# A change to a kernel

A Trainium2 kernel in raw Bass. Each change is traced through the code before it is run; then its result is given, and at the end why.

## The inputs

From the reference program:

~~~python
kernel_name = 'mk_hybrid_d1_jaxref_r8_a42d21'
~~~

The reference program's inputs, by name, type and shape:

~~~text
L0_attn_a_u: float32 [16, 256, 128]
L0_attn_a_W_in: float32 [548, 128]
L0_attn_a_conv_w: float32 [288, 1, 4]
L0_attn_a_conv_b: float32 [288]
L0_attn_a_dt_bias: float32 [4]
L0_attn_a_A_log: float32 [4]
L0_attn_a_D: float32 [4]
L0_attn_a_norm_w: float32 [256]
L0_attn_a_W_out: float32 [128, 256]
L0_attn_b_Win: float32 [512, 128]
L0_attn_b_A_log: float32 [256, 16]
L0_attn_b_WB: float32 [16, 128]
L0_attn_b_WC: float32 [16, 128]
L0_attn_b_Wdt: float32 [256, 128]
L0_attn_b_bdt: float32 [256]
L0_attn_b_dt_bias: float32 [256]
L0_attn_b_gamma: float32 [256]
L0_attn_b_beta: float32 [256]
L0_attn_b_Wout: float32 [128, 256]
L0_ffn_wqkv: float32 [2, 128, 1536]
L0_ffn_q_scale: float32 [2, 64]
L0_ffn_k_scale: float32 [2, 64]
L0_ffn_wo: float32 [2, 512, 128]
L0_ffn_ln_g: float32 [2, 128]
L0_ffn_ln_b: float32 [2, 128]
L0_ffn_w1: float32 [2, 128, 682]
L0_ffn_b1: float32 [2, 682]
L0_ffn_w2: float32 [2, 341, 128]
L0_ffn_b2: float32 [2, 128]
~~~

## The kernel

This version passes the check below. Parts that the changes do not touch are left out, as marked.

~~~python
import numpy as np
import concourse.bass as bass
from concourse import mybir
from contextlib import ExitStack
D, SEQ, BATCH = 128, 256, 16
NT = 2 * SEQ
PAIRS = BATCH // 2
NTOK = BATCH * SEQ
HEADS, DH, WINDOW, DEPTH = 8, 64, 64, 2
INNER = HEADS * DH
HID = 341
HID_TILES = [(0, 128), (128, 128), (256, HID - 256)]
DI = 256
NS = 16
# ... lines 15 to 29 left out
FIRST, N_FIRST = layout([
    ("ident", 128), ("mean128", 128), ("mean256", 128), ("ones", 128), ("le", 128), ("strict", 256),
# ... lines 32 to 35 left out
REST, N_REST = layout(
    [("rotary", 2 * 4 * DH)]
    + [(f"{name}{l}", n) for l in range(DEPTH) for name, n in LAYER]
    + [("b_win", 4 * 128), ("b_wbc", 32), ("b_wdt", 2 * 128), ("b_alog", 2 * NS), ("b_bdt", 2), ("b_dtb", 2),
       ("b_gamma", 2), ("b_beta", 2), ("b_wout", 2 * 128)])
BF, N_BF = layout([("ident16", 128), ("band", 384), ("causal", 384), ("sel", 32 * 128)])
def program(nc, x_in, first_in, rest_in, bf_in, out):
# ... lines 43 to 45 left out
    with ctx:
# ... lines 47 to 54 left out
        def F(name, a=0, b=None, p=128):
            at, n = FIRST[name]
            return first[0:p, at + a:at + (n if b is None else b)]
        def W(name, a=0, b=None, p0=0, p=128):
            at, n = REST[name]
            return rest[p0:p, at + a:at + (n if b is None else b)]
# ... lines 61 to 66 left out
        def shared(phase, shape):
            at = used.get(phase, 0)
            n = int(np.prod(shape[1:]))
            used[phase] = at + n
            assert used[phase] <= ARENA
            a = arena[0:shape[0], at:at + n]
            if len(shape) == 3:
                a = a.rearrange("p (a b) -> p a b", a=shape[1])
            if len(shape) == 4:
                a = a.rearrange("p (a b c) -> p a b c", a=shape[1], b=shape[2])
            return a
        psum = ctx.enter_context(nc.psum_tensor("psum", [128, 8, 512], f32))
        bank = [psum[:, k, :] for k in range(8)]
        STAT = bank[7]
        XC = sb("XC", [128, NT])
        CEN = sb("CEN", [128, NT])
        LSQ = sb("LSQ", [128, NT])
        LLOG = LRS = LSQ
        LRS2 = sb("LRS2", [128, NT])
        CEN2 = sb("CEN2", [128, NT])
        LSQ2 = sb("LSQ2", [128, NT])
# ... lines 88 to 95 left out
        def ln_pe(pe, n, src):
            pe.wait_ge(ln_in, n + 1)
            nc.tensor.matmul(STAT, F("mean128"), src, start=True, stop=True).then_inc(ln_mean, 1)
            pe.wait_ge(ln_sq, n + 1)
            nc.tensor.matmul(STAT, F("mean128"), LSQ[:, :], start=True, stop=True).then_inc(ln_var, 1)
        def ln_act(act, n):
# ... lines 102 to 104 left out
            nc.scalar.activation(LLOG[:, :], STAT, ACT.Ln, bias=eps_col[:, :]).then_inc(ln_log, 1)
            act.wait_ge(ln_log, n + 1)
            nc.scalar.activation(LRS[:, :], LLOG[:, :], ACT.Exp, scale=-0.5).then_inc(ln_rs, 1)
        def ln_dve(dve, n, src, dst):
            dve.wait_ge(ln_mean, n + 1)
            nc.vector.tensor_tensor(CEN[:, :], src, STAT, ALU.subtract).then_inc(ln_cen, 1)
            dve.wait_ge(ln_rs, n + 1)
            dve.wait_ge(ln_cen, n + 1)
            nc.vector.tensor_tensor(dst, pair(CEN), pair(LRS), ALU.mult).then_inc(ln_out, 1)
# ... lines 114 to 120 left out
        sg_bias = sb("sg_bias", [128, 2 * NS])
        th_bias = sb("th_bias", [128, 2 * NS])
# ... lines 123 to 134 left out
        XN = sb("XN", [128, 2, SEQ + CONV - 1])
        ZS = shared("ssd", [128, 2, NT])
        Y = shared("ssd", [128, 2, NT])
        YS = shared("ssd", [128, 2, NT])
        used["mamba"] = used["ssd"]
        XA = shared("ssd", [128, 2, NT])
        BA = shared("ssd", [NS, NT])
        CA = shared("ssd", [NS, NT])
# ... lines 143 to 145 left out
        LM = shared("ssd", [128, 2, 384])
        MM = shared("ssd", [128, 2, 384])
        XT = shared("ssd", [128, 4, DI])
# ... lines 149 to 173 left out
        R = shared("layers", [128, NTOK])
        QKT = [shared("layers", [128, 8, NT]) for _ in range(2)]
        VT = [shared("layers", [128, 4, INNER]) for _ in range(2)]
        OT = shared("layers", [128, 4, NT])
        HA = sb("HA", [128, NT])
        HF = sb("HF", [128, NT])
        HN = sb("HN", [128, NT])
        SQN = shared("layers", [128, 2, INNER])
        CQ = shared("layers", [128, 2, INNER])
# ... lines 183 to 190 left out
        PT = shared("layers", [128, 2, 384])
        GE = shared("layers", [128, 3, NT])
        S_BANK, P_BANK, O_BANK = (0, 1), 2, 4
        QK_BANK = (5, 6)
        V_BANK = bank[3]
        HID_BANK = ((V_BANK, STAT, V_BANK), (STAT, V_BANK, STAT))
# ... lines 197 to 201 left out
        f_ptp = sem("f_ptp")
        f_pta = sem("f_pta")
        f_ptd = sem("f_ptd")
        f_pv = sem("f_pv")
        f_oe = sem("f_oe")
        f_at = sem("f_at")
        f_r1 = sem("f_r1")
        f_g = sem("f_g")
        f_ge = sem("f_ge")
        f_a = sem("f_a")
        f_ga = sem("f_ga")
        f_ff = sem("f_ff")
        f_r2 = sem("f_r2")
        f_x = sem("f_x")
        f_h = sem("f_h")
        f_pj = sem("f_pj")
        f_sq = sem("f_sq")
        f_ss = sem("f_ss")
        f_sl = sem("f_sl")
        f_sr = sem("f_sr")
        f_sc = sem("f_sc")
        f_prod = sem("f_prod")
        f_rope = sem("f_rope")
        f_qk = sem("f_qk")
        f_xp = sem("f_xp")
        f_qkt = sem("f_qkt")
        f_vp = sem("f_vp")
        f_v = sem("f_v")
        class Norm:
            def __init__(self, tag):
                (self.ready, self.mean, self.cen, self.sq, self.var, self.log, self.rs, self.out) = (
                    sem(f"{tag}_{x}") for x in ("ready", "mean", "cen", "sq", "var", "log", "rs", "out"))
        inner, outer = Norm("fi"), Norm("fo")
        DEEP = 4
        XI = shared("mamba", [128, 2, NT])
        AV = shared("mamba", [128, 2, NT])
        WV = shared("mamba", [128, 2, NT])
        LV = shared("mamba", [128, 2, NT])
        PV = shared("mamba", [128, 2, NT])
        U = [shared("mamba", [128, 2, NT]) for _ in range(2)]
        LD = [shared("mamba", [128, 2, NT]) for _ in range(2)]
        BR = shared("mamba", [96, NT])
# ... lines 244 to 253 stand in the diff
        m_bb = sem("m_bb")
        m_bc = sem("m_bc")
        m_rg = sem("m_rg")
        m_ab = sem("m_ab")
        m_wu = sem("m_wu")
        m_vb = sem("m_vb")
        m_hs = sem("m_hs")
        m_pc = sem("m_pc")
        m_acc = sem("m_acc")
        m_in = sem("m_in")
        m_zp = sem("m_zp")
        m_zg = sem("m_zg")
        m_zs = sem("m_zs")
        m_vp = sem("m_vp")
        m_abs = sem("m_abs")
        m_exp = sem("m_exp")
        m_w = sem("m_w")
        m_lost = sem("m_lost")
        m_ln = sem("m_ln")
        m_max = sem("m_max")
        m_l1p = sem("m_l1p")
        m_dt = sem("m_dt")
        m_dc = sem("m_dc")
        m_ld = sem("m_ld")
        m_xp = sem("m_xp")
        m_xi = sem("m_xi")
        m_u = sem("m_u")
        m_bp = sem("m_bp")
        m_bs = sem("m_bs")
        m_bd = sem("m_bd")
        m_g = sem("m_g")
        m_mean = sem("m_mean")
        m_cen = sem("m_cen")
        m_sq = sem("m_sq")
        m_var = sem("m_var")
        m_log = sem("m_log")
        m_rs = sem("m_rs")
        m_n = sem("m_n")
        m_out = sem("m_out")
        m_x = sem("m_x")
        out_done = sem("out_done")
        block = ctx.enter_context(nc.Block())
        LN_A, LN_M = 0, PAIRS
        class Slot:
            def __init__(self, eng, ph, i, j, last=None):
                self.eng, self.ph, self.i, self.j = eng, ph, i, j
                last = j if last is None else last
                self.looped = not isinstance(i, int)
                self.post = 1 <= j and last <= SLOTS
                self.pre = -1 <= j and last <= SLOTS - 2
                self.outer = last + 2 < PAIRS
                self.last = last
            def has(self, m):
                return 0 <= self.j + m and self.last + m < SLOTS
            def side(self, m=0):
                return (self.j + m) % 2
            def layer(self, m):
                assert (self.j + m) // PAIRS == (self.last + m) // PAIRS
                return (self.j + m) // PAIRS
            def tokens(self, m):
                at = (self.j + m) % PAIRS * NT
                return bass.ds(self.i * (2 * NT) + at, NT) if self.looped else slice(at, at + NT)
            def wait(self, semaphore, per, n, slot=0):
                self.count(semaphore, 2 * per, per * (SLOTS * self.ph + self.j + slot) + n)
# ... lines 318 to 342 left out
        class Turn:
            def __init__(self, eng, i, j):
                self.eng, self.i, self.j = eng, i, j
                self.looped = not isinstance(i, int)
                self.states = 0 <= j < PAIRS
                self.before = 1 <= j
                self.after = j < PAIRS - 1
            def wait(self, semaphore, per, n, pair=0):
                const = per * (self.j + pair) + n
                if self.looped:
                    assert const > 0
                    self.eng.wait_ge(semaphore, self.i * (2 * per) + const)
                elif const > 0:
                    self.eng.wait_ge(semaphore, const)
            def tokens(self, m):
                at = (self.j + m) * NT
                return bass.ds(self.i * (2 * NT) + at, NT) if self.looped else slice(at, at + NT)
# ... lines 360 to 371 left out
        def _(sp_):
            sp_.dma_start(first[:, :], first_in).then_inc(in_first, 16)
            sp_.dma_start(X[:, :], x_in).then_inc(in_x, 16)
            sp_.dma_start(tabs16[:, :], bf_in).then_inc(in_first, 16)
            sp_.dma_start(rest[:, :], rest_in).then_inc(in_rest, 16)
            with sp_.Fori(0, PAIRS) as i:
                sp_.wait_ge(f_x, i + (PAIRS + 1))
                sp_.dma_start(out[:, bass.ds(i * NT, NT)], X[:, bass.ds(i * NT, NT)]).then_inc(out_done, 16)
            sp_.wait_ge(out_done, 16 * PAIRS)
        @block.gpsimd
        def _(pool):
            pool.wait_ge(in_first, 32)
            with pool.Fori(0, PAIRS) as i:
                pool.wait_ge(a_adt, i + 1)
                for q in range(8):
                    b, h = divmod(q, SSD_HEADS)
                    if q >= 2:
                        pool.wait_ge(a_seg, i * 8 + (q - 1))
                    a = adt[:, :].rearrange("p (b t h) -> p b t h", b=2, t=2)[:, b, :, h:h + 1]
                    nc.gpsimd.tensor_tensor(AM[:, q % 2, 0:2, :], F("strict").rearrange("p (t s) -> p t s", t=2),
                                            a.to_broadcast([128, 2, 128]), ALU.mult)
                    nc.gpsimd.tensor_tensor(AM[:, q % 2, 2, :], F("ones"), a[:, 1, :].to_broadcast([128, 128]),
                                            ALU.mult).then_inc(a_am, 1)
            def pool_slot(k):
                if k.outer:
                    if k.j > -2:
                        k.wait_pair(outer.cen, 1)
                    nc.gpsimd.tensor_copy(XC[:, :], X[:, k.tokens(2)]).then_inc(outer.ready, 1)
                if not k.pre:
                    return
                for n in range(8):
                    part = n % 2
                    k.wait(f_prod, 8, n + 1, slot=1)
                    nc.gpsimd.tensor_tensor(CQ[:, part, :], CQ[:, part, :], SQN[:, part, :], ALU.add).then_inc(f_rope, 1)
                    k.wait(f_rope, 8, n + 1, slot=1)
                    k.wait(f_sc, 8, n + 1, slot=1)
                    heads = CQ[:, part, :].rearrange("p (h d) -> p h d", d=DH)
                    nc.gpsimd.tensor_tensor(heads, heads, SC[:, part, :].unsqueeze(2).to_broadcast([128, HEADS, DH]),
                                            ALU.mult).then_inc(f_qk, 1)
            def layers_pool(ph):
                passes(pool, ph, pool_slot)
            pool.wait_ge(a_x, PAIRS)
            layers_pool(0)
            def pool_turn(t):
# ... lines 416 to 425 stand in the diff
                    if k == 23:
                        t.wait(m_ln, 1, 1, pair=1)
                        t.wait(m_lost, 1, 1, pair=1)
                        nc.gpsimd.tensor_tensor(LV[:, :, :], LV[:, :, :], AV[:, :, :], ALU.subtract).then_inc(m_l1p, 1)
                    if k == 25:
                        t.wait(m_l1p, 1, 1, pair=1)
                        t.wait(m_max, 2, 2, pair=1)
                        nc.gpsimd.tensor_tensor(LV[:, :, :], LV[:, :, :], PV[:, :, :], ALU.add).then_inc(m_dt, 1)
                    if k == 28:
                        t.wait(m_dt, 1, 1, pair=1)
                        t.wait(m_xi, 2, 2, pair=1)
                        t.wait(m_wu, STEPS, STEPS, pair=-1)
                        nc.gpsimd.tensor_tensor(U[(t.j + 1) % 2][:, :, :], LV[:, :, :], XI[:, :, :], ALU.mult).then_inc(m_u, 1)
            pairs(pool, pool_turn)
            pool.wait_ge(m_x, PAIRS)
            layers_pool(1)
        @block.tensor
        def _(pe):
            mm = nc.tensor.matmul
            pe.wait_ge(in_first, 32)
            pe.wait_ge(pre_a, 1)
            with pe.Fori(0, PAIRS) as i:
                ln_pe(pe, i + LN_A, XC[:, :])
                pe.wait_ge(ln_out, i + (LN_A + 1))
                for tt in range(4):
                    b, t = divmod(tt, 2)
                    last = mm(bank[5][:, 4 * tt:4 * tt + 4], XN[:, b, 3 + 128 * t:131 + 128 * t],
                              F("a_win", 544, 548), start=True, stop=True)
                last.then_inc(a_dt, 1)
                for k in range(2):
                    for c in range(CONV):
                        last = mm(bank[2 + k][:, :], convW[:, c, 128 * k:128 * k + 128], XN[:, :, c:c + SEQ],
                                  start=c == 0, stop=c == CONV - 1)
                    last.then_inc(a_z, 1)
                for k, dst in ((0, bank[4]), (1, bank[6])):
                    for c in range(CONV):
                        last = mm(dst[0:NS, :], convW[:, c, 256 + NS * k:256 + NS * (k + 1)], XN[:, :, c:c + SEQ],
                                  start=c == 0, stop=c == CONV - 1)
                    last.then_inc(a_z, 1)
                for k in range(2):
                    mm(bank[k][:, :], F("a_win", 128 * k, 128 * k + 128), XN[:, :, 3:3 + SEQ],
                       start=True, stop=True).then_inc(a_z, 1)
                pe.wait_ge(a_act, i * 6 + 4)
                for tt in range(4):
                    for k in range(2):
                        last = nc.tensor.transpose(bank[2 + tt // 2][:, 256 * (tt % 2) + 128 * k:256 * (tt % 2) + 128 * k + 128],
                                                   XA[:, k, 128 * tt:128 * tt + 128], F("ident"))
                    last.then_inc(a_xtp, 1)
                pe.wait_ge(a_act, i * 6 + 6)
                pe.wait_ge(a_xt, i * 4 + 4)
                def segsum(q):
# ... lines 477 to 481 left out
                    mm(seg[:, 0:128], AM[:, q % 2, 0, :], F("le"), start=False, stop=False)
                    mm(seg[:, 128:256], AM[:, q % 2, 0, :], F("ones"), start=False, stop=False)
                    mm(seg[:, 128:256], AM[:, q % 2, 2, :], F("le"), start=False, stop=False)
                    mm(seg[:, 256:384], AM[:, q % 2, 1, :], F("le"), start=False, stop=True).then_inc(a_seg, 1)
# ... lines 486 to 503 left out
                for k in range(2):
                    last = mm(STAT, F("mean256"), YS[:, k, :], start=k == 0, stop=k == 1)
                last.then_inc(a_ms, 1)
                pe.wait_ge(a_yn, i * 2 + 2)
                for k in range(2):
                    last = mm(STAT, F("a_wout", 128 * k, 128 * k + 128), Y[:, k, :], start=k == 0, stop=k == 1)
                last.then_inc(a_out, 1)
            pe.wait_ge(in_rest, 16)
            pe.wait_ge(a_x, PAIRS)
            for l in range(DEPTH):
                for g in range(2):
                    for m, (at, size) in enumerate(HID_TILES):
                        mm(bank[0][0:size, 8 * l + 3 * g + m:8 * l + 3 * g + m + 1],
                           W(f"w1{l}", HID * g + at, HID * g + at + size), W(f"lb{l}"), start=True, stop=True)
            for k in range(2):
                last = mm(bank[0][:, 16:17], W("b_wout", 128 * k, 128 * k + 128), W("b_beta", k, k + 1),
                          start=k == 0, stop=k == 1)
            last.then_inc(pre_ps, 1)
# ... lines 522 to 533 left out
            def flip(k, m, u):
                k.wait(f_p, 16, u + 1, slot=m)
                k.wait(f_pta if u % 2 else f_ptd, 8, (u + 1) // 2, slot=m)
                for c in range(3):
                    last = nc.tensor.transpose(bank[P_BANK][:, 128 * c:128 * c + 128],
                                               P[:, u % 2, 128 * c:128 * c + 128], F("ident"))
                last.then_inc(f_ptp, 1)
# ... lines 541 to 552 left out
            def out_projection(k, half):
# ... lines 554 to 558 left out
                for j in (2 * half, 2 * half + 1):
                    last = mm(STAT, W(f"wo{l}", 128 * j, 128 * j + 128), OT[:, j, :], start=j == 0, stop=j == 3)
                if half:
                    last.then_inc(f_at, 1)
            def inner_mean(k):
                k.wait(inner.ready, 1, 1, slot=-1)
                mm(STAT, F("mean128"), HF[:, :], start=True, stop=True).then_inc(inner.mean, 1)
            def inner_var(k):
                k.wait(inner.sq, 1, 1, slot=-1)
                mm(STAT, F("mean128"), LSQ[:, :], start=True, stop=True).then_inc(inner.var, 1)
            def hidden(k, half, m, done):
                at, size = HID_TILES[m]
                mm(HID_BANK[half][m][0:size, :], W(f"w1{k.layer(-1)}", half * HID + at, half * HID + at + size), HN[:, :],
                   start=True, stop=True).then_inc(done, 1)
            def gate_half(k, m):
                if m == 0:
                    k.wait(inner.out, 1, 1, slot=-1)
                elif m == 1:
# ... lines 577 to 589 left out
            def down_projection(k, m):
                size = HID_TILES[m][1]
                k.wait(f_ga, 3, max(m, 1) + 1, slot=-1)
                last = mm(STAT, W(f"w2{k.layer(-1)}", 128 * m, 128 * m + 128, p=size), GE[0:size, m, :],
                          start=m == 0, stop=m == 2)
                if m == 2:
                    last.then_inc(f_ff, 1)
            def outer_mean(k):
# ... lines 598 to 601 left out
                mm(STAT, F("mean128"), XC[:, :], start=True, stop=True).then_inc(outer.mean, 1)
            def outer_var(k):
                k.wait_pair(outer.sq, 2)
                mm(STAT, F("mean128"), LSQ2[:, :], start=True, stop=True).then_inc(outer.var, 1)
            def project(k, n):
# ... lines 607 to 610 left out
                mm(bank[QK_BANK[part]], HA[:, 128 * tt:128 * tt + 128],
                   W(f"wqkv{k.layer(1)}", INNER * part, INNER * part + INNER), start=True, stop=True).then_inc(f_pj, 1)
            def project_v(k, tt):
# ... lines 614 to 617 left out
                mm(V_BANK, HA[:, 128 * tt:128 * tt + 128], W(f"wqkv{k.layer(1)}", 2 * INNER, 3 * INNER),
                   start=True, stop=True).then_inc(f_vp, 1)
            def to_features(k, n):
                part = n % 2
                k.wait(f_qk, 8, n + 1, slot=1)
                for c in range(4):
                    last = nc.tensor.transpose(bank[QK_BANK[part]][:, 128 * c:128 * c + 128],
                                               CQ[:, part, 128 * c:128 * c + 128], F("ident"))
                last.then_inc(f_xp, 1)
            def pe_dense(k, h):
# ... lines 628 to 631 left out
                if k.post:
                    if h in (5, 6):
                        out_projection(k, h - 5)
                    elif h == 9:
                        inner_mean(k)
                    elif h == 13:
                        inner_var(k)
                    elif h == 17:
                        gate_half(k, 0)
                        gate_half(k, 1)
                    elif h == 18:
                        gate_half(k, 2)
                    elif h in (19, 20, 22):
                        other_half(k, (19, 20, 22).index(h))
                    elif h in (23, 24, 25):
                        down_projection(k, h - 23)
                if k.pre:
                    if item(h, 5) is not None:
                        to_features(k, item(h, 5))
                    if item(h, 0) is not None:
                        project(k, item(h, 0))
                    if h in (2, 8, 14, 27):
                        project_v(k, (2, 8, 14, 27).index(h))
            def pe_slot(k):
                for u in range(16):
                    if k.unit(u + 2):
                        scores(k, *k.unit(u + 2))
                    pe_dense(k, 2 * u)
                    if k.unit(u):
                        flip(k, *k.unit(u))
                    pe_dense(k, 2 * u + 1)
                    if k.unit(u - 1):
                        weigh(k, *k.unit(u - 1))
            def layers_pe(ph):
                passes(pe, ph, pe_slot)
            layers_pe(0)
            def spread(t, s, column, dst, done):
                mm(dst, T16("sel", 128 * column, 128 * column + 128, p=96), BS[t.j % 2][:, :],
                   start=True, stop=True).then_inc(done, 1)
            def spread_b(t, s):
                t.wait(m_vb, STEPS, 2 * s - 2)
                if s == 0:
                    t.wait(m_bs, 3, 3)
                spread(t, s, s, B_BANK[s % 2], m_bb)
# ... lines 676 to 700 stand in the diff
                else:
# ... lines 702 to 708 stand in the diff
                elif k == 14:
                    pe_wait_ln(t, ln_sq)
                    mm(SIDE, F("mean128"), LSQ[:, :], start=True, stop=True).then_inc(ln_var, 1)
                elif k == 18:
                    pe_wait_ln(t, ln_out)
                    t.wait(m_x, 1, 1, pair=-1)
                    for half, dst in enumerate((SIDE, STAT)):
                        mm(dst, W("b_wdt", 128 * half, 128 * half + 128), HN[:, :], start=True, stop=True).then_inc(m_vp, 1)
                elif k in (21, 22):
                    half = k - 21
                    t.wait(m_max, 2, half + 1, pair=1)
                    mm((SIDE, STAT)[half], W("b_win", 128 * half, 128 * half + 128), HN[:, :],
                       start=True, stop=True).then_inc(m_xp, 1)
                elif k == 24:
                    t.wait(m_xi, 2, 1, pair=1)
                    mm(SIDE[0:32, :], W("b_wbc"), HN[:, :], start=True, stop=True).then_inc(m_bp, 1)
            def pe_wait_ln(t, semaphore):
                t.wait(semaphore, 1, LN_M + 1, pair=1)
            def pe_turn(t):
                if t.states:
                    spread_b(t, 0)
                    spread_c(t, 0)
                    spread_b(t, 1)
# ... lines 732 to 740 stand in the diff
                    if t.before:
                        pe_ending(t, k)
                    if t.after:
                        pe_beginning(t, k)
                    if t.states:
# ... lines 746 to 752 stand in the diff
        def _(act):
            A = nc.scalar.activation
            EXP_LN = "natural_log_exp_and_others"
            nc.scalar.preload_act_table_set(EXP_LN)
            act.wait_ge(in_first, 32)
            A(a_exp[:, :], F("a_alog"), ACT.Exp).then_inc(pre_aexp, 1)
            act.wait_ge(pre_a, 1)
            with act.Fori(0, PAIRS) as i:
                nc.scalar.preload_act_table_set(EXP_LN)
                ln_act(act, i + LN_A)
                act.wait_ge(a_spd, i * 2 + 1)
                A(sp[:, 1, :], sp[:, 0, :], ACT.Abs).then_inc(a_sp, 1)
                act.wait_ge(a_sp, i * 3 + 1)
                A(sp[:, 2, :], sp[:, 1, :], ACT.Exp, scale=-1.0).then_inc(a_sp, 1)
                act.wait_ge(a_spd, i * 2 + 2)
                A(sp[:, 4, :], sp[:, 3, :], ACT.Ln).then_inc(a_sp, 1)
                for k in range(2):
                    act.wait_ge(a_z, i * 6 + (k + 1))
                    A(XA[:, k, :], bank[2 + k][:, :], ACT.Silu, bias=F("a_convb", k, k + 1)).then_inc(a_act, 1)
                for k, (dst, src) in enumerate(((BA, bank[4]), (CA, bank[6]))):
                    act.wait_ge(a_z, i * 6 + (k + 3))
                    A(dst[:, :], src[0:NS, :], ACT.Silu, bias=F("a_convb_bc", k, k + 1, p=NS)).then_inc(a_act, 1)
                for k in range(2):
                    act.wait_ge(a_z, i * 6 + (k + 5))
                    A(ZS[:, k, :], bank[k][:, :], ACT.Silu).then_inc(a_act, 1)
                nc.scalar.preload_act_table_set(EXP_LN)
                for q in range(8):
                    act.wait_ge(a_seg, i * 8 + (q + 1))
                    if q >= 2:
                        act.wait_ge(a_mm, i * 8 + (q - 1))
                    A(LM[:, q % 2, :], bank[q % 2][:, 0:384], ACT.Exp).then_inc(a_lm, 1)
                for k in range(2):
                    act.wait_ge(a_yg, i * 2 + (k + 1))
                    A(YS[:, k, :], Y[:, k, :], ACT.Square).then_inc(a_ysq, 1)
                act.wait_ge(a_ms, i + 1)
                A(LLOG[:, :], STAT, ACT.Ln, bias=eps_col[:, :]).then_inc(a_log, 1)
                act.wait_ge(a_log, i + 1)
                A(LRS[:, :], LLOG[:, :], ACT.Exp, scale=-0.5).then_inc(a_rs, 1)
            act.wait_ge(pre_b, 1)
            def exponentials(k, m, u):
                k.wait(f_nb, 16, u + 1, slot=m)
                k.wait(f_ptp, 16, u - 1, slot=m)
# ... lines 795 to 839 left out
            def act_dense(k, h):
# ... lines 841 to 846 left out
                if k.outer and h == 5:
                    inverse_root(outer, outer_at, STAT, LSQ2[:, :])
                if k.post and h == 12:
                    square_centred(inner, inner_at, CEN[:, :], LSQ[:, :])
                if k.post and h == 14:
                    inverse_root(inner, inner_at, STAT, LSQ[:, :])
# ... lines 853 to 878 left out
            def act_ending(t, k):
                if k == 7:
                    for half in range(2):
                        t.wait(m_cen, 2, half + 1, pair=-1)
                        A(YS[:, half, :], Y[:, half, :], ACT.Square).then_inc(m_sq, 1)
                elif k == 11:
                    nc.scalar.preload_act_table_set(EXP_LN)
                    t.wait(m_var, 1, 1, pair=-1)
                    A(LRS2[:, :], STAT, ACT.Ln, bias=eps_col[:, :]).then_inc(m_log, 1)
# ... lines 888 to 890 left out
            def act_beginning(t, k):
# ... lines 892 to 894 left out
                elif k == 17:
# ... lines 896 to 901 left out
                elif k == 21:
# ... lines 903 to 905 left out
                    for half in range(2):
                        t.wait(m_vp, 2, half + 1, pair=1)
                        A(AV[:, half, :], (SIDE, STAT)[half], ACT.Abs, bias=dt_bias_b[:, half:half + 1]).then_inc(m_abs, 1)
# ... lines 909 to 913 left out
                elif k in (24, 25):
                    half = k - 24
                    t.wait(m_xp, 2, half + 1, pair=1)
                    A(XI[:, half, :], (SIDE, STAT)[half], ACT.Copy).then_inc(m_xi, 1)
                elif k == 26:
                    t.wait(m_bp, 1, 1, pair=1)
                    t.wait(m_bc, NS, NS, pair=-1)
                    A(BS[(t.j + 1) % 2][0:32, :], SIDE[0:32, :], ACT.Copy).then_inc(m_bs, 1)
                elif k in (28, 30):
# ... lines 923 to 926 left out
                elif k == 31:
# ... lines 928 to 931 left out
            def act_turn(t):
                for k in range(STEPS):
                    if t.states:
                        c = NS * (k % 2) + k // 2
# ... lines 936 to 938 left out
                        t.wait(m_wu, STEPS, k + 1 - DEEP)
                        A(RG[:, k % DEEP, :], d, ACT.Sigmoid, bias=sg_bias[:, c:c + 1], scale=-1.0).then_inc(m_rg, 1)
                        t.wait(m_hs, 2 * STEPS, 2 * (k + 1 - DEEP))
                        A(AB[:, k % DEEP, :], d, ACT.Tanh, bias=th_bias[:, c:c + 1], scale=-0.5).then_inc(m_ab, 1)
                        if k in (6, 9):
                            half = k // 3 - 2
                            t.wait(m_zp, 2, half + 1)
                            t.wait(m_g, 2, 2, pair=-1)
# ... lines 947 to 955 left out
        def _(dve):
            v = nc.vector
            TT, TS, STT = v.tensor_tensor, v.tensor_scalar, v.scalar_tensor_tensor
# ... lines 959 to 967 left out
            for c in range(CONV):
                last = TT(convW[:, c, :], F("a_win", 256, 544), F("a_convw", 288 * c, 288 * c + 288), ALU.mult)
            for k in range(2):
                last = TS(F("a_wout", 128 * k, 128 * k + 128), F("a_wout", 128 * k, 128 * k + 128),
                          F("a_normw", k, k + 1), None, ALU.mult)
            last.then_inc(pre_a, 1)
            dve.wait_ge(in_x, 16)
            dve.wait_ge(pre_a, 1)
            with dve.Fori(0, PAIRS) as i:
                xs = X[:, bass.ds(i * NT, NT)]
# ... lines 978 to 981 left out
                TT(sp[:, 0, :], bank[5][:, 0:16], F("a_dtb"), ALU.add).then_inc(a_spd, 1)
# ... lines 983 to 990 left out
                TT(sp[:, 5, :], sp[:, 5, :], sp[:, 6, :], ALU.add)
                TT(sp[:, 4, :], sp[:, 4, :], sp[:, 6, :], ALU.add).then_inc(a_adt1, 1)
                dve.wait_ge(a_adt1, i * 7 + 3)
                v.reciprocal(sp[:, 7, :], sp[:, 5, :])
                TT(sp[:, 4, :], sp[:, 4, :], sp[:, 2, :], ALU.mult).then_inc(a_adt1, 1)
                dve.wait_ge(a_adt1, i * 7 + 4)
                TT(sp[:, 4, :], sp[:, 4, :], sp[:, 7, :], ALU.mult).then_inc(a_adt1, 1)
# ... lines 998 to 1000 left out
                STT(adt[:, :], sp[:, 8, :], -1.0, a_exp[:, :], ALU.mult, ALU.mult).then_inc(a_adt, 1)
                v.tensor_copy(sp[:, 9, :], sp[:, 8, :]).then_inc(a_adt1, 1)
                dve.wait_ge(a_adt1, i * 7 + 7)
                for tt in range(4):
                    dve.wait_ge(a_xtp, i * 4 + (2 * (tt // 2) + 2))
                    TT(XT[:, tt, :].rearrange("p (h d) -> p h d", h=SSD_HEADS),
                       bank[2 + tt // 2][:, 256 * (tt % 2):256 * (tt % 2) + 256].rearrange("p (h d) -> p h d", h=SSD_HEADS),
                       sp[:, 9, 4 * tt:4 * tt + 4].unsqueeze(2).to_broadcast([128, SSD_HEADS, DH]), ALU.mult).then_inc(a_xt, 1)
                dve.wait_ge(a_cb, i * 2 + 2)
                for q in range(8):
# ... lines 1011 to 1013 left out
                    TT(MM[:, q % 2, :], LM[:, q % 2, :], bank[4 + 2 * (q // 4)][:, 0:384], ALU.mult).then_inc(a_mm, 1)
                dve.wait_ge(a_y, i * 8 + 8)
                for k in range(2):
                    STT(Y[:, k, :], XA[:, k, :], F("a_d", k, k + 1), bank[2 + k][:, :], ALU.mult, ALU.add).then_inc(a_yd, 1)
                for k in range(2):
                    dve.wait_ge(a_yd, i * 2 + (k + 1))
                    TT(Y[:, k, :], Y[:, k, :], ZS[:, k, :], ALU.mult).then_inc(a_yg, 1)
                dve.wait_ge(a_rs, i + 1)
                for k in range(2):
                    dve.wait_ge(a_yg, i * 2 + (k + 1))
                    TT(Y[:, k, :], Y[:, k, :], LRS[:, :], ALU.mult).then_inc(a_yn, 1)
                dve.wait_ge(a_out, i + 1)
                TT(xs, xs, STAT, ALU.add).then_inc(a_x, 1)
            dve.wait_ge(in_rest, 16)
            dve.wait_ge(pre_ps, 1)
            for l in range(DEPTH):
                for g in range(2):
                    for m, (at, size) in enumerate(HID_TILES):
                        c = 3 * g + m
                        TT(b1f[0:size, l, c:c + 1], bank[0][0:size, 8 * l + c:8 * l + c + 1],
                           W(f"b1{l}", c, c + 1, p=size), ALU.add)
                TS(W(f"w1{l}"), W(f"w1{l}"), W(f"lg{l}"), None, ALU.mult)
                for t in range(2):
                    TT(tab[:, l, t, :, :].rearrange("p a d -> p (a d)"), W("rotary", 4 * DH * t, 4 * DH * t + 4 * DH),
                       W(f"qks{l}"), ALU.mult)
            v.tensor_copy(out_bias_b[:, :], bank[0][:, 16:17])
            for k in range(2):
                TS(W("b_wout", 128 * k, 128 * k + 128), W("b_wout", 128 * k, 128 * k + 128), W("b_gamma", k, k + 1),
                   None, ALU.mult)
            TT(dt_bias_b[:, :], W("b_bdt"), W("b_dtb"), ALU.add)
            TS(sg_bias[:, :], W("b_alog"), -1.0, float(np.log(2.0)), ALU.mult, ALU.add)
            TS(th_bias[:, :], W("b_alog"), -0.5, float(0.5 * np.log(2.0)), ALU.mult, ALU.add).then_inc(pre_b, 1)
            dve.wait_ge(pre_b, 1)
            dve.wait_ge(a_x, PAIRS)
            def shifted(src, dst, done):
                TS(dst[0:64, :], src[0:64, :], 1.0, None, ALU.mult)
                TS(dst[64:128, :].rearrange("p (b t) -> p b t", b=2)[:, :, 1:],
                   src[64:128, :].rearrange("p (b t) -> p b t", b=2)[:, :, 0:SEQ - 1], 1.0, None, ALU.mult).then_inc(done, 1)
# ... lines 1052 to 1056 left out
            def probabilities(k, m, u):
# ... lines 1058 to 1060 left out
                TS(P[:, u % 2, 64:256], P[:, u % 2, 64:256], RC[:, u % 2, 0:1], None, ALU.mult)
                TS(P[:, u % 2, 256:384], P[:, u % 2, 256:384], RC[:, u % 2, 1:2], None, ALU.mult).then_inc(f_p, 1)
# ... lines 1063 to 1066 left out
            def after_attention(k):
                r = R[:, k.tokens(-1)]
                k.wait(f_at, 1, 1, slot=-1)
                TT(r, r, STAT, ALU.add).then_inc(f_r1, 1)
                k.wait(f_r1, 1, 1, slot=-1)
                shifted(r, HF, inner.ready)
            def centre(norm, wait, src, mean, dst):
                wait(norm.mean)
                TT(dst, src, mean, ALU.subtract).then_inc(norm.cen, 1)
            def normalise(norm, wait, centred, root, dst):
                wait(norm.rs)
                wait(norm.cen)
                TT(dst, centred, root, ALU.mult).then_inc(norm.out, 1)
            def gated(k, m):
                size = HID_TILES[m][1]
                k.wait(f_a, 3, m + 1, slot=-1)
                STT(GE[0:size, m, :], HID_BANK[0][m][0:size, :], b1f[0:size, k.layer(-1), m:m + 1],
                    GE[0:size, m, :], ALU.add, ALU.mult).then_inc(f_ga, 1)
            def after_feed_forward(k):
                r = R[:, k.tokens(-1)]
                k.wait(f_ff, 1, 1, slot=-1)
                STT(r, STAT, W(f"b2{k.layer(-1)}"), r, ALU.add, ALU.add).then_inc(f_r2, 1)
                if k.layer(-1) == DEPTH - 1:
                    k.wait(f_r2, 1, 1, slot=-1)
                    xs = X[:, k.tokens(-1)]
                    TT(xs, xs, r, ALU.add).then_inc(f_x, 1)
# ... lines 1093 to 1100 left out
            def products(k, n):
# ... lines 1102 to 1107 left out
                TT(CQ[:, part, :].rearrange("p (h d) -> p h d", h=HEADS), bank[QK_BANK[part]].rearrange("p (h d) -> p h d", h=HEADS),
                   t[:, part, :].unsqueeze(1).to_broadcast([128, HEADS, DH]), ALU.mult)
                y = SQN[:, part, :].rearrange("p (h r d) -> p h r d", h=HEADS, r=2)
                for r in range(2):
                    sin = t[:, 2 + part, 32 * r:32 * r + 32].unsqueeze(1).to_broadcast([128, HEADS, 32])
                    last = TT(y[:, :, r, :], x[:, :, 1 - r, :], sin, ALU.mult)
                last.then_inc(f_prod, 1)
# ... lines 1115 to 1122 left out
            def dve_dense(k, h):
                def inner_at(semaphore):
                    k.wait(semaphore, 1, 1, slot=-1)
                def outer_at(semaphore):
                    k.wait_pair(semaphore, 2)
                if k.pre and h == 0:
                    begin_slot(k)
                if k.outer and h == 2:
                    centre(outer, outer_at, XC[:, :], STAT, CEN2[:, :])
                if k.outer and h == 7:
                    normalise(outer, outer_at, CEN2[:, :], LSQ2[:, :], R[:, k.tokens(2)])
                if k.post:
                    if h == 7:
                        after_attention(k)
                    elif h == 11:
                        centre(inner, inner_at, HF[:, :], STAT, CEN[:, :])
                    elif h == 16:
                        normalise(inner, inner_at, CEN[:, :], LSQ[:, :], HN[:, :])
                    elif h in (21, 22, 23):
                        gated(k, h - 21)
                    elif h == 27:
                        after_feed_forward(k)
                if k.pre:
                    if item(h, 2) is not None:
                        sums(k, item(h, 2))
                        products(k, item(h, 2))
                    if item(h, 4) is not None:
                        clipped(k, item(h, 4))
            def dve_slot(k):
                for u in range(16):
                    if k.unit(u + 2):
                        maxima(k, *k.unit(u + 2))
                    dve_dense(k, 2 * u)
                    if k.unit(u + 1):
                        probabilities(k, *k.unit(u + 1))
                    dve_dense(k, 2 * u + 1)
                    if u % 2 and k.unit(u):
                        flipped_dve(k, *k.unit(u))
            def layers_dve(ph):
                passes(dve, ph, dve_slot)
            layers_dve(0)
            dve.wait_ge(f_x, PAIRS)
            def times_b(t, k):
                if k % 2 == 0:
# ... lines 1167 to 1173 stand in the diff
                t.wait(m_pc, STEPS, k - 1)
                for b in range(2):
                    cols = slice(SEQ * b, SEQ * b + SEQ)
                    v.tensor_tensor_scan(HS[:, k % 2, cols], AB[:, k % DEEP, cols], VB[:, k % 2, cols], 0.0,
                                         ALU.mult, ALU.add).then_inc(m_hs, 1)
            def times_c(t, k):
# ... lines 1180 to 1187 stand in the diff
                    t.wait(m_zs, 2, k + 1, pair=-1)
                    TT(Y[:, k, :], ZS[:, k, :], ACC_BANK[k], ALU.mult).then_inc(m_g, 1)
                elif k in (3, 4):
                    half = k - 3
                    t.wait(m_mean, 1, 1, pair=-1)
                    t.wait(m_g, 2, half + 1, pair=-1)
                    TT(Y[:, half, :], Y[:, half, :], STAT, ALU.subtract).then_inc(m_cen, 1)
                elif k in (9, 10):
                    half = k - 9
# ... lines 1197 to 1203 stand in the diff
            def silu(t, half):
                t.wait(m_zg, 2, half + 1)
                TT(ZS[:, half, :], ZS[:, half, :], SIDE, ALU.mult).then_inc(m_zs, 1)
            def dve_beginning(t, k):
                if k == 7:
                    t.wait(ln_cen, 1, LN_M + 1)
                    TS(XC[:, :], X[:, t.tokens(1)], 1.0, None, ALU.mult).then_inc(m_in, 1)
                elif k == 12:
                    t.wait(ln_mean, 1, LN_M + 1, pair=1)
                    t.wait(m_in, 1, 1, pair=1)
                    TT(CEN[:, :], XC[:, :], SIDE, ALU.subtract).then_inc(ln_cen, 1)
                elif k == 16:
                    t.wait(ln_rs, 1, LN_M + 1, pair=1)
                    t.wait(ln_cen, 1, LN_M + 1, pair=1)
                    t.wait(m_bp, 1, 1)
                    t.wait(m_zp, 2, 2)
                    TT(HN[:, :], CEN[:, :], LRS[:, :], ALU.mult).then_inc(ln_out, 1)
                elif k == 19:
                    t.wait(m_exp, 1, 1, pair=1)
                    t.wait(m_ld, 1, 1)
                    TS(WV[:, :, :], AV[:, :, :], 1.0, None, ALU.add).then_inc(m_w, 1)
                elif k == 20:
                    for half in range(2):
                        TS(PV[:, half, :], (SIDE, STAT)[half], dt_bias_b[:, half:half + 1], 0.0,
                           ALU.add, ALU.max).then_inc(m_max, 1)
                elif k == 21:
                    t.wait(m_w, 1, 1, pair=1)
                    STT(AV[:, :, :], WV[:, :, :], -1.0, AV[:, :, :], ALU.add, ALU.subtract).then_inc(m_lost, 1)
                elif k in (25, 27):
                    part = (k - 25) // 2
                    bs = BS[(t.j + 1) % 2]
                    t.wait(m_bs, 3, part + 1, pair=1)
                    if part:
                        t.wait(m_bd, 2, 1, pair=1)
                    TT(BR[32 * part + 32:32 * part + 64, :], BR[32:64, :] if part else SIDE[0:32, :],
                       bs[32 * part:32 * part + 32, :], ALU.subtract).then_inc(m_bd, 1)
                elif k == 28:
                    t.wait(m_dt, 1, 1, pair=1)
                    t.wait(m_ln, 1, 1, pair=1)
                    TS(WV[:, :, :], LV[:, :, :], 1e-19, None, ALU.max).then_inc(m_dc, 1)
            def dve_turn(t):
                if t.states:
                    times_b(t, 0)
                    times_b(t, 1)
                    states(t, 0)
                for k in range(STEPS + 1):
                    if t.states:
                        if k >= 1:
                            times_c(t, k - 1)
                        if k + 2 < STEPS:
                            times_b(t, k + 2)
                        if k + 1 < STEPS:
                            states(t, k + 1)
                    if t.before:
                        dve_ending(t, k)
                    if t.states and k in (4, 7):
# ... lines 1260 to 1265 left out
def shape_tables():
# ... lines 1267 to 1270 left out
    half = np.arange(0, DH, 2, dtype=np.float32)
# ... lines 1272 to 1282 left out
    f = {"ident": np.eye(128, dtype=np.float32), "mean128": one / 128, "mean256": one / 256, "ones": one,
# ... lines 1284 to 1304 left out
def kernel(**inputs):
# ... lines 1306 to 1316 left out
    f.update({
        "a_win": A["W_in"].T, "a_convw": np.tile(A["conv_w"][:, 0, :].T.reshape(1, -1), (128, 1)),
        "a_convb": cols(A["conv_b"][:256, None], 2), "a_convb_bc": A["conv_b"][256:].reshape(2, NS).T,
# ... lines 1320 to 1333 left out
    r.update({
        "b_win": B["Win"].T, "b_wbc": np.concatenate([B["WB"], B["WC"]]).T, "b_wdt": B["Wdt"].T,
        "b_alog": cols(B["A_log"], 2), "b_bdt": cols(B["bdt"][:, None], 2), "b_dtb": cols(B["dt_bias"][:, None], 2),
        "b_gamma": cols(B["gamma"][:, None], 2), "b_beta": cols(B["beta"][:, None], 2), "b_wout": cols(B["Wout"].T, 2)})
# ... lines 1338 to 1346 left out
~~~

## The check

Each version is built for the chip and then run in the instruction-level simulator with its race detector on. The run must end, and the outputs must be finite and agree with the reference within bounds. A version can fail by a data race, a semaphore race, a deadlock, NaN or inf, wrong values, a read of memory that it has not written, or a refusal by the build. The simulator fills memory that was never written with NaN and refuses most reads of bytes that still belong to an earlier tile. The race detector takes semaphore waits and drains, with what follows from them, as order. Queue order serves between TensorE's matmuls and transposes, except in the row-tile case below; on another engine it does not order a compute instruction's write after an earlier compute instruction's read, whatever the distance. It also counts as data races, when nothing orders them, two engines on one PSUM bank and 32-partition quadrant, reads included; two matmuls from different row tiles of one tiling mode into one bank and quadrant; and two Pool instructions in which different Q7 cores both read or both write the same 16 partitions, the cores being counted from each operand's start partition. A wait on an engine's compute instruction covers its earlier compute instructions. Most reads of SBUF or PSUM bytes last written under another tensor's name are refused, padding included.

## Change 1, to the kernel above

~~~diff
--- before.py
+++ after.py
@@ -244,10 +244,10 @@
         BS = [sb(f"BS{k}", [96, NT], bf16) for k in range(2)]
         RG = shared("mamba", [128, DEEP, NT])
         AB = shared("mamba", [128, DEEP, NT])
-        WU = shared("mamba", [128, 2, NT])
+        WU = shared("mamba", [128, DEEP, NT])
         VB = shared("mamba", [128, 2, NT])
         HS = shared("mamba", [128, 2, NT])
-        PC = shared("mamba", [128, 2, NT])
+        PC = shared("mamba", [128, DEEP, NT])
         B_BANK, C_BANK, ACC_BANK = (bank[0], bank[2]), (bank[1], bank[3]), (bank[4], bank[5])
         SIDE = bank[6]
         STEPS = 2 * NS
@@ -416,10 +416,10 @@
                 for k in range(STEPS):
                     if t.states:
                         t.wait(m_rg, STEPS, k + 1)
-                        t.wait(m_vb, STEPS, k - 1)
+                        t.wait(m_vb, STEPS, k + 1 - DEEP)
                         if k == 0:
                             t.wait(m_u, 1, 1)
-                        nc.gpsimd.tensor_tensor(WU[:, k % 2, :], RG[:, k % DEEP, :], U[t.j % 2][:, k % 2, :],
+                        nc.gpsimd.tensor_tensor(WU[:, k % DEEP, :], RG[:, k % DEEP, :], U[t.j % 2][:, k % 2, :],
                                                 ALU.mult).then_inc(m_wu, 1)
                     if not t.after:
                         continue
@@ -676,25 +676,23 @@
             def spread_c(t, s):
                 t.wait(m_pc, STEPS, 2 * s - 2)
                 spread(t, s, NS + s, C_BANK[s % 2], m_bc)
-            def statistic(t, source, done):
-                for k in range(2):
-                    last = mm(STAT, F("mean256"), source[:, k, :], start=k == 0, stop=k == 1)
-                last.then_inc(done, 1)
+            def half_sum(k, weight, source, done):
+                last = mm(STAT, weight(k), source[:, k, :], start=k == 0, stop=k == 1)
+                if k:
+                    last.then_inc(done, 1)
             def pe_ending(t, k):
-                if k == 1:
-                    t.wait(m_g, 2, 2, pair=-1)
-                    if t.states:
+                if k in (1, 2):
+                    t.wait(m_g, 2, k, pair=-1)
+                    if t.states and k == 1:
                         t.wait(m_max, 2, 2)
                         t.wait(m_xi, 2, 2)
-                    statistic(t, Y, m_mean)
-                elif k == 6:
-                    t.wait(m_sq, 2, 2, pair=-1)
-                    statistic(t, YS, m_var)
-                elif k == 11:
-                    t.wait(m_n, 2, 2, pair=-1)
-                    for half in range(2):
-                        last = mm(STAT, W("b_wout", 128 * half, 128 * half + 128), Y[:, half, :], start=half == 0, stop=half == 1)
-                    last.then_inc(m_out, 1)
+                    half_sum(k - 1, lambda half: F("mean256"), Y, m_mean)
+                elif k in (6, 7):
+                    t.wait(m_sq, 2, k - 5, pair=-1)
+                    half_sum(k - 6, lambda half: F("mean256"), YS, m_var)
+                elif k in (11, 12):
+                    t.wait(m_n, 2, k - 10, pair=-1)
+                    half_sum(k - 11, lambda half: W("b_wout", 128 * half, 128 * half + 128), Y, m_out)
             def project_z(t, half):
                 if half == 0:
                     t.wait(m_bd, 2, 1)
@@ -702,7 +700,7 @@
                     t.wait(m_zs, 2, 1)
                 mm(SIDE, W("b_win", 256 + 128 * half, 384 + 128 * half), HN[:, :], start=True, stop=True).then_inc(m_zp, 1)
             def pe_beginning(t, k):
-                if k == 11:
+                if k == 10:
                     t.wait(m_in, 1, 1, pair=1)
                     t.wait(m_zs, 2, 2)
                     mm(SIDE, F("mean128"), XC[:, :], start=True, stop=True).then_inc(ln_mean, 1)
@@ -732,9 +730,9 @@
                     spread_c(t, 1)
                 for k in range(STEPS):
                     if t.states:
+                        if k % 2 == 0 and k // 2 + 2 < NS:
+                            spread_b(t, k // 2 + 2)
                         if k % 2 == 0 and 2 <= k < STEPS - 2:
-                            spread_b(t, k // 2 + 1)
-                        if k % 2 and 2 <= k < STEPS - 2:
                             spread_c(t, k // 2 + 1)
                         if k in (2, 5):
                             project_z(t, k // 3)
@@ -746,7 +744,7 @@
                         t.wait(m_pc, STEPS, k + 1)
                         if k < 2:
                             t.wait(m_g, 2, k + 1, pair=-1)
-                        mm(ACC_BANK[k % 2], F("ident"), PC[:, k % 2, :], start=k < 2, stop=k >= STEPS - 2).then_inc(m_acc, 1)
+                        mm(ACC_BANK[k % 2], F("ident"), PC[:, k % DEEP, :], start=k < 2, stop=k >= STEPS - 2).then_inc(m_acc, 1)
             pairs(pe, pe_turn)
             layers_pe(1)
         @block.scalar
@@ -1167,7 +1165,7 @@
                     t.wait(m_bb, NS, k // 2 + 1)
                 t.wait(m_wu, STEPS, k + 1)
                 t.wait(m_hs, 2 * STEPS, 2 * k - 2)
-                TT(VB[:, k % 2, :], WU[:, k % 2, :], B_BANK[k // 2 % 2], ALU.mult).then_inc(m_vb, 1)
+                TT(VB[:, k % 2, :], WU[:, k % DEEP, :], B_BANK[k // 2 % 2], ALU.mult).then_inc(m_vb, 1)
             def states(t, k):
                 t.wait(m_vb, STEPS, k + 1)
                 t.wait(m_ab, STEPS, k + 1)
@@ -1180,8 +1178,8 @@
                 if k % 2 == 0:
                     t.wait(m_bc, NS, k // 2 + 1)
                 t.wait(m_hs, 2 * STEPS, 2 * k + 2)
-                t.wait(m_acc, STEPS, k - 1)
-                TT(PC[:, k % 2, :], HS[:, k % 2, :], C_BANK[k // 2 % 2], ALU.mult).then_inc(m_pc, 1)
+                t.wait(m_acc, STEPS, k + 1 - DEEP)
+                TT(PC[:, k % DEEP, :], HS[:, k % 2, :], C_BANK[k // 2 % 2], ALU.mult).then_inc(m_pc, 1)
             def dve_ending(t, k):
                 if k in (0, 1):
                     t.wait(m_acc, STEPS, STEPS - 1 + k, pair=-1)
@@ -1197,7 +1195,7 @@
                     t.wait(m_rs, 1, 1, pair=-1)
                     t.wait(m_cen, 2, half + 1, pair=-1)
                     TT(Y[:, half, :], Y[:, half, :], LRS2[:, :], ALU.mult).then_inc(m_n, 1)
-                elif k == 13:
+                elif k == 15:
                     xs = X[:, t.tokens(-1)]
                     t.wait(m_out, 1, 1, pair=-1)
                     STT(xs, STAT, out_bias_b[:, :], xs, ALU.add, ALU.add).then_inc(m_x, 1)
~~~

### Trace

1. Diff, hunk by hunk.
   - Buffers: `WU` and `PC` go from 2 to `DEEP` = 4 slots in the "mamba" arena.
   - Pool: the write goes to `WU[:, k % DEEP, :]` and the `m_vb` wait falls from `k - 1` to `k + 1 - DEEP`.
   - PE `pe_ending`: `statistic` becomes `half_sum`, with one matmul into `STAT` (bank 7) at k = 1, 2, then 6, 7, then 11, 12. The waits on `m_g`, `m_sq` and `m_n` become per half.
   - PE `pe_beginning`: the `ln_mean` matmul into `SIDE` moves from k = 11 to 10.
   - PE `pe_turn`: `spread_b` runs one s further ahead and `spread_c` moves to even k. The accumulation reads `PC[:, k % DEEP, :]`.
   - DVE: `times_b` reads `WU[:, k % DEEP, :]`. `times_c` writes `PC[:, k % DEEP, :]` and waits `m_acc` at `k + 1 - DEEP`. The `m_x` update moves from k = 13 to 15.

2. Space. Printed "mamba" elements per partition are ZS, Y, YS 3072; XI to PV 5120; U and LD 4096; BR 512; RG and AB 4096; WU 2048; VB 1024; HS 1024; PC 2048. The sum is 23040, or 92160 bytes. The value of `ARENA` and lines 183 to 190 are left out, so the bound cannot be formed. The printed "layers" buffers alone come to 22784. No finding rests on this.

3. `WU` ring. Pool step k overwrites the slot that `times_b(k-4)` read. Its wait is `m_vb` >= 32j + k - 3, which is the count after `times_b(k-4)`. For k = 0 the slot was last read at step 28 of the turn before, and 32j - 3 = 32(j-1) + 29 is the count after step 28. For k = 31 the wait is 28, after step 27. DVE reads slot k%4 after `t.wait(m_wu, STEPS, k + 1)`. Since 32 is a multiple of 4, slots line up across turns. The looped assertion wants const > 0, and j >= 1 gives at least 29. ACT already uses the same form on `m_wu`.

4. `PC` ring. `times_c(k)` waits `m_acc` >= k - 3, after matmul k-4, the last reader of that slot. The matmul reads after `t.wait(m_pc, STEPS, k + 1)`. C-bank reuse still waits `m_pc` at 2s - 2, which covers both readers of s-2. This ring closes.

5. Spreads. `spread_b` runs at even k with s = k//2 + 2 < 16, so k = 0..26 gives s = 2..15, added to 0 and 1 before the loop. `spread_c` runs at k = 2..28 and gives s = 2..15. All 16 of each are issued. Overwriting `B_BANK[s % 2]` waits `m_vb` >= 2s - 2, after `times_b(2s-3)`, the last reader of s-2.
   Could the earlier issue deadlock? PE at even k waits `m_vb` >= k + 2, that is `times_b(k+1)`, which DVE issues in its iteration k-1. At k = 6 this is `times_b(7)` in DVE iteration 5. The preceding DVE work needs `times_c(4)`, whose `m_bc` count 3 came from `spread_c(2)` at PE k = 2, and the ending at iteration 3, whose `m_mean` comes from PE k = 2. PE at k = 2 needs `m_vb` 4 from DVE iteration 1 and `m_pc` 2 from iteration 2, and `m_g` 2 comes from iteration 1. No cycle appears there.

6. `half_sum` arithmetic. Half 0 has `start=True`, half 1 `stop=True`, and only half 1 increments. Between k = 1 and 2 the printed PE work writes B, C, ACC and SIDE banks, not `STAT`. The same holds for 6 to 7 and 11 to 12. The accumulation group is therefore not cleared between its halves, and the counts of `m_mean`, `m_var` and `m_out` stay one per pair.

7. `STAT` at k = 1. `m_max` and `m_xi` still guard the first half, so the earlier DVE and ACT reads of `STAT` precede it. The previous turn's `m_x` read precedes DVE's `m_g` increment on the same engine, and a wait covers earlier instructions. The next question is k = 6.

8. `STAT` at k = 6. Old code waited `m_sq` for 2 before any write of the variance. New code is `t.wait(m_sq, 2, k - 5, pair=-1)`, so half 0 waits for 1. Which reads of the mean does that cover?
   DVE reads at k = 3 and k = 4: `TT(Y[:, half, :], Y[:, half, :], STAT, ALU.subtract).then_inc(m_cen, 1)`. ACT at k = 7 runs `t.wait(m_cen, 2, half + 1, pair=-1)` then `Square`, incrementing `m_sq`. So `m_sq` count 1 follows only `m_cen` count 1, the half 0 subtraction. The half 1 subtraction, which reads `STAT`, is later in the DVE queue and is not implied.

9. Does something else order it in turns with states? At PE k = 6, `spread_b(t, 5)` comes before `pe_ending` and waits `m_vb` >= 8, that is `times_b(7)`. DVE issues that in iteration 5, after `dve_ending(t, 4)`. A wait covers the engine's earlier instructions, so the half 1 subtraction is done. Turns with states are safe.

10. The final turn. `self.states = 0 <= j < PAIRS` and `self.before = 1 <= j`; endings serve pair j-1, so pair 7 ends in the turn j = 8. `pairs` itself is left out, but only j = 8 can end the last pair. There `t.states` is false, and `t.after` is false too. PE therefore issues only the endings: `m_g` 1, matmul, `m_g` 2, matmul with `m_mean`, then the wait on `m_sq` for 1, and the variance matmul for half 0 with `start=True` into `STAT`. No spread or accumulation wait stands in between.
    With j = 8 the numbers are these: PE waits `m_sq` >= 15, and ACT's first square waits `m_cen` >= 15. DVE's half 1 subtraction raises `m_cen` to 16 and reads `STAT`. Nothing makes PE see 16 before it writes. DVE's own waits for half 1 are `m_mean` and `m_g`, both earlier events. The PE write and the DVE read of bank 7 are unordered. The Trainium skill's PSUM page names TensorE write against VectorE read in one bank and quadrant as a collision that needs a semaphore.

11. The remaining places. At k = 11 the wait `m_n` >= 1 follows `m_rs`, which follows ACT's read of the variance in `STAT`, so half 0 of the output is safe. At k = 10 `SIDE` waits `m_zs` 2 as before, and `m_in` comes from DVE k = 7. The `m_x` update at k = 15 precedes the next `STAT` writes at k = 18, which wait `m_x` through `t.wait(m_x, 1, 1, pair=-1)`.

12. Forecast. The rings, spreads and accumulation groups close. One fault remains and does not depend on the schedule: in the last turn the first variance matmul overwrites `STAT` with no order after the DVE half 1 subtraction that reads it. In time the subtraction probably ends first, so values could survive, but the detector judges by order. The arena bound is a small residual risk of a refusal. A data race on PSUM bank 7 is expected first.

Verdict before the run: it fails with a data race (chance of passing: 6 in 100).

### Result

The version failed with a data race.

~~~text
PsumBankConflict: PSUM bank conflict (core 0): PE WRITE(psum) and the earlier DVE READ(psum) both use PSUM bank 7, partitions 0-31, and nothing orders them: the earlier instruction is DVE instruction #3474 and engine PE is only synchronized with DVE instructions through #3473.
Prior Instruction I-21363 : DVE TensorTensor wait:S[m_g]>=16 out=[dt.float32@arena_set+1536:[[24832, 128], [1, 512]]] in=[dt.float32@arena_set+1536:[[24832, 128], [1, 512]], dt.float32@psum_set+3584:[[4096, 128], [1, 512]]] op=AluOpType.subtract  update:S[m_cen]++1
Current Instruction I-6421 :  PE Matmult wait:S[m_sq]>=15 out=[dt.float32@psum_set+3584:[[4096, 128], [1, 512]]] in=[dt.float32@arena_set+2048:[[24832, 128], [1, 512]], dt.float32@first_set+256:[[2892, 128], [1, 128]]] start_tensor_calc=True stop_tensor_calc=False tile_size=(128, 128) tile_position=(0, 0) 
~~~

## Trying a fix

Steps 8 to 10 found this. PE's `m_sq>=15` matmul overwrites bank 7; DVE #3474, waiting `m_g>=16`, is the half 1 subtraction, while PE is ordered only through #3473. The repair adds `m_cen` 2 before that write; both squares need not be awaited.

~~~diff
--- before.py
+++ after.py
@@ -689,4 +689,5 @@
                     half_sum(k - 1, lambda half: F("mean256"), Y, m_mean)
                 elif k in (6, 7):
+                    t.wait(m_cen, 2, 2, pair=-1)
                     t.wait(m_sq, 2, k - 5, pair=-1)
                     half_sum(k - 6, lambda half: F("mean256"), YS, m_var)
~~~

In turn j = 8 PE now waits `m_cen` >= 16 before the first variance matmul, so both subtractions have read `STAT`; the per-half `m_sq` waits stay. DVE raises that count after `m_mean`, which PE has already issued, so no cycle forms. `m_g` and `m_n` guard their own first halves. No buffer grows. The remaining risk is a hidden fault after this turn, chiefly where the second layers pass reuses the arena. Chance of passing: 88 in 100.

The patched version passed the check.

The pass confirms that the added wait closes the reported race and that no later fault the check can see was hidden, the second layers pass included; the patched version was not run on a chip. It cures the fault. At k = 7 the wait is redundant. It gives up only the unsafe overlap; waiting for both squares at k = 6 would also do, but takes back part of that split.

## Why change 1 failed

The deciding rule is in the check: accesses by two engines to one PSUM bank and quadrant, reads included, must be ordered by semaphore waits or drains, or by what follows from them. The Trainium skill's PSUM page adds that the hardware does not arbitrate, so a chip could collide if the two accesses overlap. Before the change, the wait for both squares protected these lines, since each square follows its own half's subtraction.

The trace in hindsight. Steps 8 to 10 decided it: the one-square wait, the cover from `spread_b`, and the turn without states.

The message gives the arena 24832 elements per partition, so step 2's 23040 fits, and the build reached the simulator. It also bears out the j = 8 turn, which step 10 inferred because `pairs` is left out. The patched version, with the same rings and spreads, settles steps 3 to 5 and 11 for the check; step 11 rested partly on left-out lines for `m_rs`. The message names the DVE read as the earlier access, in line with step 12's "probably ends first" for that run, but nothing fixes that order.

To carry over. When a wait for both halves is split so that a PSUM write starts after the first, check that every reader of the old bank contents, including the second half's, is still ordered before that write. Check it also in the last turn, where other loop work that supplied the order may be absent.
